# Issue-order rework of the DLRM tower loop, with gram evacuation split between ScalarE and VectorE and the VectorE compress step cut in two

A Trainium2 kernel in raw Bass, reviewed for correctness before it was run.

## The reference

~~~python
import numpy as np
import jax
import jax.numpy as jnp
def _softmax(x, axis=-1):
    return jax.nn.softmax(x, axis=axis)
def _gelu(x):
    return jax.nn.gelu(x, approximate=True)
def _silu(x):
    return jax.nn.silu(x)
def _sigmoid(x):
    return jax.nn.sigmoid(x)
def _layernorm(x, axis=-1, eps=1e-05):
    m = jnp.mean(x, axis=axis, keepdims=True)
    v = jnp.var(x, axis=axis, keepdims=True)
    return (x - m) / jnp.sqrt(v + eps)
def _scatter_add(tgt, idx, src, axis=0):
    return tgt.at[idx].add(src)
def _segment_sum(src, seg, n):
    return jax.ops.segment_sum(src, seg, n)
kernel_name = 'mk_dlrm_tower_d1_rec_r8_be10d7'
def setup_inputs(seed: int=0):
    np.random.seed(seed)
    _w = jnp.asarray
    def _rec_inputs():
        import jax
        import jax.numpy as jnp
        _tk = jax.random.key(seed)
        ids = jnp.stack([jax.random.randint(jax.random.fold_in(_tk, 200 + f), (2048,), 0, v, jnp.int32) for f, v in enumerate([125000, 1000, 12500, 12500, 12500, 12500, 12500, 12500, 12500, 1250, 12500, 12500, 1000, 1000, 1000, 1250, 1000, 1000, 1000, 1250, 1000, 1250, 1000, 1000, 1000, 1000])], axis=1)
        tbl_0 = 0.05 * jax.random.normal(jax.random.fold_in(_tk, 500 + 0), (125000, 128), jnp.float32)
        tbl_1 = 0.05 * jax.random.normal(jax.random.fold_in(_tk, 500 + 1), (1000, 128), jnp.float32)
        tbl_2 = 0.05 * jax.random.normal(jax.random.fold_in(_tk, 500 + 2), (12500, 128), jnp.float32)
        tbl_3 = 0.05 * jax.random.normal(jax.random.fold_in(_tk, 500 + 3), (12500, 128), jnp.float32)
        tbl_4 = 0.05 * jax.random.normal(jax.random.fold_in(_tk, 500 + 4), (12500, 128), jnp.float32)
        tbl_5 = 0.05 * jax.random.normal(jax.random.fold_in(_tk, 500 + 5), (12500, 128), jnp.float32)
        tbl_6 = 0.05 * jax.random.normal(jax.random.fold_in(_tk, 500 + 6), (12500, 128), jnp.float32)
        tbl_7 = 0.05 * jax.random.normal(jax.random.fold_in(_tk, 500 + 7), (12500, 128), jnp.float32)
        tbl_8 = 0.05 * jax.random.normal(jax.random.fold_in(_tk, 500 + 8), (12500, 128), jnp.float32)
        tbl_9 = 0.05 * jax.random.normal(jax.random.fold_in(_tk, 500 + 9), (1250, 128), jnp.float32)
        tbl_10 = 0.05 * jax.random.normal(jax.random.fold_in(_tk, 500 + 10), (12500, 128), jnp.float32)
        tbl_11 = 0.05 * jax.random.normal(jax.random.fold_in(_tk, 500 + 11), (12500, 128), jnp.float32)
        tbl_12 = 0.05 * jax.random.normal(jax.random.fold_in(_tk, 500 + 12), (1000, 128), jnp.float32)
        tbl_13 = 0.05 * jax.random.normal(jax.random.fold_in(_tk, 500 + 13), (1000, 128), jnp.float32)
        tbl_14 = 0.05 * jax.random.normal(jax.random.fold_in(_tk, 500 + 14), (1000, 128), jnp.float32)
        tbl_15 = 0.05 * jax.random.normal(jax.random.fold_in(_tk, 500 + 15), (1250, 128), jnp.float32)
        tbl_16 = 0.05 * jax.random.normal(jax.random.fold_in(_tk, 500 + 16), (1000, 128), jnp.float32)
        tbl_17 = 0.05 * jax.random.normal(jax.random.fold_in(_tk, 500 + 17), (1000, 128), jnp.float32)
        tbl_18 = 0.05 * jax.random.normal(jax.random.fold_in(_tk, 500 + 18), (1000, 128), jnp.float32)
        tbl_19 = 0.05 * jax.random.normal(jax.random.fold_in(_tk, 500 + 19), (1250, 128), jnp.float32)
        tbl_20 = 0.05 * jax.random.normal(jax.random.fold_in(_tk, 500 + 20), (1000, 128), jnp.float32)
        tbl_21 = 0.05 * jax.random.normal(jax.random.fold_in(_tk, 500 + 21), (1250, 128), jnp.float32)
        tbl_22 = 0.05 * jax.random.normal(jax.random.fold_in(_tk, 500 + 22), (1000, 128), jnp.float32)
        tbl_23 = 0.05 * jax.random.normal(jax.random.fold_in(_tk, 500 + 23), (1000, 128), jnp.float32)
        tbl_24 = 0.05 * jax.random.normal(jax.random.fold_in(_tk, 500 + 24), (1000, 128), jnp.float32)
        tbl_25 = 0.05 * jax.random.normal(jax.random.fold_in(_tk, 500 + 25), (1000, 128), jnp.float32)
        _rk = jax.random.fold_in(_tk, 7)
        r_dense_x = -0.000514642 + 1.00011 * jax.random.normal(jax.random.fold_in(_rk, 101), (2048, 128), jnp.float32)
        W_top1 = 0.0456912 * jax.random.normal(jax.random.fold_in(_tk, 801), (479, 512), jnp.float32)
        W_top2 = 0.0441942 * jax.random.normal(jax.random.fold_in(_tk, 802), (512, 256), jnp.float32)
        W_top3 = 0.0625 * jax.random.normal(jax.random.fold_in(_tk, 803), (256, 1), jnp.float32)
        b_top1 = jnp.zeros((512,), jnp.float32)
        b_top2 = jnp.zeros((256,), jnp.float32)
        return (r_dense_x, ids, tbl_0, tbl_1, tbl_2, tbl_3, tbl_4, tbl_5, tbl_6, tbl_7, tbl_8, tbl_9, tbl_10, tbl_11, tbl_12, tbl_13, tbl_14, tbl_15, tbl_16, tbl_17, tbl_18, tbl_19, tbl_20, tbl_21, tbl_22, tbl_23, tbl_24, tbl_25, W_top1, b_top1, W_top2, b_top2, W_top3)
    r_dense_x, ids, tbl_0, tbl_1, tbl_2, tbl_3, tbl_4, tbl_5, tbl_6, tbl_7, tbl_8, tbl_9, tbl_10, tbl_11, tbl_12, tbl_13, tbl_14, tbl_15, tbl_16, tbl_17, tbl_18, tbl_19, tbl_20, tbl_21, tbl_22, tbl_23, tbl_24, tbl_25, W_top1, b_top1, W_top2, b_top2, W_top3 = _rec_inputs()
    def _L0_rec_setup():
        import jax, jax.numpy as jnp
        import numpy as np
        F = 26
        D = 128
        B = 2048
        _TRIU_I, _TRIU_J = np.triu_indices(F + 1, k=1)
        _TRIU_I = jnp.asarray(_TRIU_I)
        _TRIU_J = jnp.asarray(_TRIU_J)
        key = jax.random.key(seed)
        k1, k2 = jax.random.split(key)
        sparse_x = jax.random.normal(k1, (B, F, D), dtype=jnp.float32)
        dense_x = jax.random.normal(k2, (B, D), dtype=jnp.float32)
        return {'sparse_x': sparse_x, 'dense_x': dense_x}
    _L0_rec_all = _L0_rec_setup()
    _L0_rec_in = {k: v for k, v in _L0_rec_all.items() if k in ()}
    del _L0_rec_all
    return {'r_dense_x': r_dense_x, 'ids': ids, 'tbl_0': tbl_0, 'tbl_1': tbl_1, 'tbl_2': tbl_2, 'tbl_3': tbl_3, 'tbl_4': tbl_4, 'tbl_5': tbl_5, 'tbl_6': tbl_6, 'tbl_7': tbl_7, 'tbl_8': tbl_8, 'tbl_9': tbl_9, 'tbl_10': tbl_10, 'tbl_11': tbl_11, 'tbl_12': tbl_12, 'tbl_13': tbl_13, 'tbl_14': tbl_14, 'tbl_15': tbl_15, 'tbl_16': tbl_16, 'tbl_17': tbl_17, 'tbl_18': tbl_18, 'tbl_19': tbl_19, 'tbl_20': tbl_20, 'tbl_21': tbl_21, 'tbl_22': tbl_22, 'tbl_23': tbl_23, 'tbl_24': tbl_24, 'tbl_25': tbl_25, 'W_top1': W_top1, 'b_top1': b_top1, 'W_top2': W_top2, 'b_top2': b_top2, 'W_top3': W_top3}
def reference(r_dense_x, ids, tbl_0, tbl_1, tbl_2, tbl_3, tbl_4, tbl_5, tbl_6, tbl_7, tbl_8, tbl_9, tbl_10, tbl_11, tbl_12, tbl_13, tbl_14, tbl_15, tbl_16, tbl_17, tbl_18, tbl_19, tbl_20, tbl_21, tbl_22, tbl_23, tbl_24, tbl_25, W_top1, b_top1, W_top2, b_top2, W_top3):
    import jax
    import jax.numpy as jnp
    def _L0_rec_ref(sparse_x, dense_x):
        import jax, jax.numpy as jnp
        import numpy as np
        F = 26
        D = 128
        B = 2048
        _TRIU_I, _TRIU_J = np.triu_indices(F + 1, k=1)
        _TRIU_I = jnp.asarray(_TRIU_I)
        _TRIU_J = jnp.asarray(_TRIU_J)
        combined = jnp.concatenate([sparse_x, dense_x[:, None, :]], axis=1)
        interact = jnp.einsum('bfd,bgd->bfg', combined, combined)
        return interact[:, _TRIU_I, _TRIU_J]
    e = jnp.stack([tbl_0[ids[:, 0]], tbl_1[ids[:, 1]], tbl_2[ids[:, 2]], tbl_3[ids[:, 3]], tbl_4[ids[:, 4]], tbl_5[ids[:, 5]], tbl_6[ids[:, 6]], tbl_7[ids[:, 7]], tbl_8[ids[:, 8]], tbl_9[ids[:, 9]], tbl_10[ids[:, 10]], tbl_11[ids[:, 11]], tbl_12[ids[:, 12]], tbl_13[ids[:, 13]], tbl_14[ids[:, 14]], tbl_15[ids[:, 15]], tbl_16[ids[:, 16]], tbl_17[ids[:, 17]], tbl_18[ids[:, 18]], tbl_19[ids[:, 19]], tbl_20[ids[:, 20]], tbl_21[ids[:, 21]], tbl_22[ids[:, 22]], tbl_23[ids[:, 23]], tbl_24[ids[:, 24]], tbl_25[ids[:, 25]]], axis=1)
    z = _L0_rec_ref(e, r_dense_x)
    z = z.reshape(z.shape[0], -1)
    h = jnp.concatenate([z, r_dense_x], axis=1)
    h = jnp.maximum(h @ W_top1 + b_top1, 0.0)
    h = jnp.maximum(h @ W_top2 + b_top2, 0.0)
    y = h @ W_top3
    return y
_drawn_inputs = setup_inputs
def setup_inputs(seed=0):
    import zlib
    import numpy as np
    out = dict(_drawn_inputs(seed))
    spreads = {'b_top1': (0.0, 0.1), 'b_top2': (0.0, 0.1)}
    factors = {}
    for name, (base, spread) in spreads.items():
        noise = np.random.default_rng([zlib.crc32(name.encode()), seed]).standard_normal(out[name].shape)
        drawn = base * np.exp(spread * noise) if base else spread * noise
        out[name] = jnp.asarray(drawn.astype(out[name].dtype))
    for name, factor in factors.items():
        out[name] = (out[name] * factor).astype(out[name].dtype)
    return out
~~~

## The kernel before

This version passed the check below.

~~~python
from contextlib import ExitStack
import concourse.bass as bass
from concourse import mybir
ALU = mybir.AluOpType
ACT = mybir.ActivationFunctionType
F32 = mybir.dt.float32
F32R = mybir.dt.float32r
I32 = mybir.dt.int32
P = 128
SPARSE = 26
FEATS = SPARSE + 1
FPAD = 32
GSLOTS = FEATS + 1
GCOLS = 2 * GSLOTS - 2
LOW0 = GSLOTS - 1
D = 128
TILE = 128
TPI = 2
NB = TILE * TPI
QUADS = TILE // 4
STEPS = 8
QPS = QUADS // STEPS
GSN = TPI * STEPS
PICKED = [1, 12, 13, 14, 16, 17, 18, 20]
GATHERED = [f for f in range(SPARSE) if f not in PICKED]
NP_, NGA = len(PICKED), len(GATHERED)
SLOTS = GATHERED + [SPARSE] + PICKED
ROWS, CHUNKS = 125, 8
OH_BUFS = 2
HALF = len(PICKED) // 2
T_GROUPS = [range(g, min(g + 4, NGA + 1)) for g in range(0, NGA + 1, 4)]
NT = len(T_GROUPS)
NTURNS = TPI * NT
NGROUPS = NP_ + NTURNS
ORDER = [
    ("pick", 0), ("turn", 0, 0), ("pick", 1), ("turn", 0, 1), ("pick", 2), ("turn", 0, 2), ("pairs", 1),
    ("pick", 3), ("turn", 0, 3), ("pick", 4), ("turn", 0, 4), ("pick", 5), ("turn", 1, 0),
    ("pick", 6), ("turn", 1, 1), ("pick", 7), ("turn", 1, 2), ("layer", 0),
    ("gram", 0, 0), ("gram", 0, 1), ("turn", 1, 3), ("layer", 1), ("gram", 0, 2), ("gram", 0, 3), ("turn", 1, 4), ("layer", 2),
    ("gram", 0, 4), ("gram", 0, 5), ("layer", 3), ("gram", 0, 6), ("gram", 0, 7), ("layer", 4),
    ("gram", 1, 0), ("gram", 1, 1), ("layer", 5), ("gram", 1, 2), ("gram", 1, 3), ("layer", 6),
    ("gram", 1, 4), ("gram", 1, 5), ("pairs", 0), ("gram", 1, 6), ("gram", 1, 7),
]
CONVERT_AT = ("pick", 4)
BANKED = [e for e in ORDER if e[0] in ("pick", "turn")]
TURNS = [e for e in ORDER if e[0] == "turn"]
assert NP_ % 2 == 0 and NGROUPS % 2 == 0 and len(BANKED) == NGROUPS
def steps(first):
    return [e for e in ORDER if not (first and (e[0] == "layer" or e == ("pairs", 1)))]
def group(*what):
    return BANKED.index(what)
def turned(t):
    return group("turn", t, NT - 1) + 1
def pair_blocks():
    return [
        (1, 0, 0, 16, 16, 11),
        (1, 0, 0, 8, 8, 8),
        (1, 0, 16, 8, 24, 3),
        (3, 8, 0, 4, 4, 4),
        (6, 4, 0, 2, 2, 2),
        (1, 0, 24, 2, 26, 1),
        (13, 2, 0, 1, 1, 1),
    ]
def pair_order():
    def row(f, g):
        f, g = sorted((SLOTS[f], SLOTS[g]))
        return f * (FEATS - 1) - f * (f - 1) // 2 + g - f - 1
    return [row(f0 + n * step + r, g0 + n * step + c)
            for blocks, step, f0, rows, g0, cols in pair_blocks()
            for n in range(blocks) for r in range(rows) for c in range(cols)]
NPAIRS = FEATS * (FEATS - 1) // 2
KC = 4
ZPAD = (KC - 1) * P
def dlrm_tower(nc, dense_x, ids, picked_ids, tables, w1_pairs, w1_dense, b1, w2, b2, w3, out):
    B = dense_x.shape[0]
    ITERS = B // NB
    H1 = w1_pairs.shape[1]
    H2 = w2.shape[1]
    O1, O2 = H1 // P, H2 // P
    with ExitStack() as ctx:
        def sb(name, shape, dt=F32):
            return ctx.enter_context(nc.sbuf_tensor(name, shape, dt))
        def sem(name):
            return ctx.enter_context(nc.semaphore(name))
        idx = [sb(f"idx{t}", [P, SPARSE], I32) for t in range(TPI)]
        emb = [sb(f"emb{t}", [P, NGA + 1, D]) for t in range(TPI)]
        HIGH, LOW = 0, 1
        embT = sb("embT", [P, TPI, QUADS, 2, 4, FPAD], F32R)
        table_hi = sb("table_hi", [P, NP_, CHUNKS, D], F32R)
        table_lo = sb("table_lo", [P, NP_, CHUNKS, D], F32R)
        pids = sb("pids", [P, NP_, NB], I32)
        pidf = pids.bitcast(F32)
        onehot = [sb(f"onehot{k}", [P, CHUNKS, NB], F32R) for k in range(OH_BUFS)]
        row_int = sb("row_int", [P, 1], I32)
        row0 = sb("row0", [P, 1])
        dense = [sb(f"dense{t}", [P, D]) for t in range(TPI)]
        grams = sb("grams", [P, 2, GCOLS, FPAD])
        gram = grams[:, 0]
        gramT = grams[:, 1]
        z = sb("z", [P, ZPAD])
        zT = sb("zT", [P, KC, NB])
        h1T = sb("h1T", [P, O1, NB])
        h2T = zT[:, 0:O2, :]
        y_row = h1T[0:1, 0, :]
        w1_sb = sb("w1_sb", [P, KC, H1])
        w2_sb = sb("w2_sb", [P, O1, H2])
        small = sb("small", [P, O2 + O1 + O2])
        w3_sb, b1_sb, b2_sb = small[:, 0:O2], small[:, O2:O2 + O1], small[:, O2 + O1:O2 + O1 + O2]
        ident = sb("ident", [P, P])
        staged = [buf[0:ROWS, at:at + CHUNKS * D] for buf, size in (
            (grams.rearrange("p r x f -> p (r x f)"), 2 * GCOLS * FPAD), (zT.rearrange("p c b -> p (c b)"), KC * NB),
            (h1T.rearrange("p c b -> p (c b)"), O1 * NB), (w1_sb.rearrange("p c n -> p (c n)"), KC * H1),
            (w2_sb.rearrange("p c n -> p (c n)"), O1 * H2))
            for at in range(0, size - CHUNKS * D + 1, CHUNKS * D)][:NP_]
        assert len(staged) == NP_
        group_ps = [ctx.enter_context(nc.psum_tensor(f"group_ps{k}", [P, 512], F32)) for k in range(2)]
        gram_ps = [ctx.enter_context(nc.psum_tensor(f"gram_ps{k}", [P, 2, 512], F32)) for k in range(2)]
        mlp_ps = ctx.enter_context(nc.psum_tensor("mlp_ps", [P, 1024], F32))
        s_weights = sem("s_weights")
        s_zero = sem("s_zero")
        s_zpad = sem("s_zpad")
        s_ident0 = sem("s_ident0")
        s_ident = sem("s_ident")
        s_rows = sem("s_rows")
        s_row0 = sem("s_row0")
        s_staged = [sem(f"s_staged{k}") for k in range(NP_)]
        s_hi = sem("s_hi")
        s_lo = sem("s_lo")
        s_pids = [sem(f"s_pids{h}") for h in range(2)]
        s_pidf = [sem(f"s_pidf{h}") for h in range(2)]
        s_onehot = sem("s_onehot")
        s_ids = [sem(f"s_ids{t}") for t in range(TPI)]
        s_dense = [sem(f"s_dense{t}") for t in range(TPI)]
        s_dense1 = [sem(f"s_dense1{t}") for t in range(TPI)]
        s_gathered = [sem(f"s_gathered{t}") for t in range(TPI)]
        s_gathering = sem("s_gathering")
        s_group = sem("s_group")
        s_out = sem("s_out")
        s_low = sem("s_low")
        s_gram = sem("s_gram")
        s_gout = sem("s_gout")
        s_gramT = sem("s_gramT")
        s_sum = sem("s_sum")
        s_z = sem("s_z")
        s_zt = sem("s_zt")
        s_zT = sem("s_zT")
        s_h1 = sem("s_h1")
        s_h1T = sem("s_h1T")
        s_h2 = sem("s_h2")
        s_h2T = sem("s_h2T")
        s_y = sem("s_y")
        s_yrow = sem("s_yrow")
        s_stored = sem("s_stored")
        ids_t = ids.rearrange("(n p) f -> n p f", p=TILE)
        dense_t = dense_x.rearrange("(n p) d -> n p d", p=TILE)
        out_t = out.rearrange("(n a b) o -> n a (b o)", a=1, b=NB)
        WEIGHT_LOADS = 7
        block = ctx.enter_context(nc.Block())
        @block.sync
        def _(sp):
            def load_ids(i, t):
                sp.dma_start(idx[t][:], ids_t[i * TPI + t]).then_inc(s_ids[t], 16)
            def load_dense(i, t):
                sp.dma_start(emb[t][:, NGA, :], dense_t[i * TPI + t]).then_inc(s_dense[t], 16)
            def load_dense1(i, t):
                sp.dma_start(dense[t][:], dense_t[i * TPI + t]).then_inc(s_dense1[t], 16)
            def load_pids(i, h):
                part = slice(h * HALF, (h + 1) * HALF)
                sp.dma_start(pids[:, part, :], picked_ids[i][part].partition_broadcast(P)).then_inc(s_pids[h], 16)
            def store(i):
                sp.wait_ge(s_yrow, i + 1)
                sp.dma_start(out_t[i], y_row[:]).then_inc(s_stored, 16)
            load_ids(0, 0)
            load_ids(0, 1)
            load_pids(0, 0)
            load_pids(0, 1)
            for k, f in enumerate(PICKED):
                rows = tables[f].rearrange("(p c) d -> p (c d)", c=CHUNKS)
                for p0, p1 in ((0, ROWS // 16 * 16), (ROWS // 16 * 16, ROWS)):
                    sp.dma_start(staged[k][p0:p1, :], rows[p0:p1]).then_inc(s_staged[k], 16)
            load_dense(0, 0)
            load_dense(0, 1)
            sp.wait_ge(s_zero, 2)
            sp.dma_start(w1_sb[:, 0:KC - 2, :],
                         w1_pairs[0:(KC - 2) * P].rearrange("(c p) n -> p c n", p=P)).then_inc(s_weights, 16)
            sp.dma_start(w1_sb[0:NPAIRS - (KC - 2) * P, KC - 2, :], w1_pairs[(KC - 2) * P:NPAIRS]).then_inc(s_weights, 16)
            sp.dma_start(w1_sb[:, KC - 1, :], w1_dense).then_inc(s_weights, 16)
            sp.dma_start(w2_sb[:], w2.rearrange("(c p) n -> p c n", p=P)).then_inc(s_weights, 16)
            with nc.allow_non_contiguous_dma(reason="small vectors"):
                sp.dma_start(w3_sb, w3.rearrange("(c p) n -> p (c n)", p=P)).then_inc(s_weights, 16)
                sp.dma_start(b1_sb, b1.rearrange("(c p) -> p c", p=P)).then_inc(s_weights, 16)
                sp.dma_start(b2_sb, b2.rearrange("(c p) -> p c", p=P)).then_inc(s_weights, 16)
            def alongside(i, first):
                sp.wait_ge(s_gathered[0], i * (16 * NGA) + 16 * NGA)
                load_ids(i + 1, 0)
                if not first:
                    sp.wait_ge(s_zt, i * TPI - 1)
                    load_dense1(i, 0)
                sp.wait_ge(s_onehot, i * NP_ + HALF)
                load_pids(i + 1, 0)
                if not first:
                    sp.wait_ge(s_zt, i * TPI)
                    load_dense1(i, 1)
                sp.wait_ge(s_group, i * NGROUPS + turned(0))
                load_dense(i + 1, 0)
                sp.wait_ge(s_gathered[1], i * (16 * NGA) + 16 * NGA)
                load_ids(i + 1, 1)
                sp.wait_ge(s_onehot, i * NP_ + NP_)
                load_pids(i + 1, 1)
                sp.wait_ge(s_group, i * NGROUPS + turned(1))
                load_dense(i + 1, 1)
                if not first:
                    store(i - 1)
            for t in range(TPI):
                load_dense1(0, t)
            alongside(0, True)
            with sp.Fori(1, ITERS - 1) as i:
                alongside(i, False)
            for t in range(TPI):
                sp.wait_ge(s_zt, (ITERS - 2) * TPI + t + 1)
                load_dense1(ITERS - 1, t)
            store(ITERS - 2)
            store(ITERS - 1)
            sp.wait_ge(s_stored, 16 * ITERS)
        @block.gpsimd
        def _(pool):
            nc.gpsimd.iota(row_int[:], pattern=[[0, 1]], base=0, channel_multiplier=-CHUNKS).then_inc(s_rows, 1)
            nc.gpsimd.memset(ident[:], 0.0).then_inc(s_ident0, 1)
            pool.wait_ge(s_ident0, 1)
            nc.gpsimd.affine_select(out=ident[:], in_=ident[:], compare_op=ALU.not_equal, fill=1.0, base=0,
                                    pattern=[[-1, P]], channel_multiplier=1).then_inc(s_ident, 1)
            def gathers(i, first):
                for t in range(TPI):
                    pool.wait_ge(s_ids[t], i * 16 + 16)
                    if not first:
                        pool.wait_ge(s_group, i * NGROUPS + (turned(t) - NGROUPS))
                    pool.sem_inc(s_gathering, 1)
                    for n, f in enumerate(GATHERED):
                        nc.gpsimd.indirect_dma_start(
                            out=emb[t][:, n, :], out_offset=None, in_=tables[f],
                            in_offset=bass.IndirectOffsetOnAxis(ap=idx[t][:, f:f + 1], axis=0),
                        ).then_inc(s_gathered[t], 16)
            gathers(0, True)
            with pool.Fori(1, ITERS) as i:
                gathers(i, False)
        @block.tensor
        def _(pe):
            pe.wait_ge(s_ident, 1)
            def wait_bank(i, n, first):
                before = BANKED[n - 2]
                if first and n < 2:
                    return
                if before[0] == "turn":
                    pe.wait_ge(s_low, i * NTURNS + (TURNS.index(before) + 1 - (NTURNS if n < 2 else 0)))
                else:
                    pe.wait_ge(s_out, i * NGROUPS + (n - 1))
            def pick(i, k, first):
                n = group("pick", k)
                wait_bank(i, n, first)
                if first:
                    pe.wait_ge(s_lo, k + 1)
                pe.wait_ge(s_onehot, i * NP_ + k + 1)
                for r, part in enumerate((table_hi, table_lo)):
                    for c in range(CHUNKS):
                        mm = pe.matmul(group_ps[n % 2][:, r * NB:(r + 1) * NB], part[0:ROWS, k, c, :],
                                       onehot[k % OH_BUFS][0:ROWS, c, :], start=(c == 0), stop=(c == CHUNKS - 1))
                mm.then_inc(s_group, 1)
            def turn(i, t, g, first):
                n = group("turn", t, g)
                if g == 0:
                    pe.wait_ge(s_gathered[t], i * (16 * NGA) + 16 * NGA)
                    pe.wait_ge(s_dense[t], i * 16 + 16)
                wait_bank(i, n, first)
                for k, f in enumerate(T_GROUPS[g]):
                    mm = pe.transpose(group_ps[n % 2][:, k * P:(k + 1) * P], emb[t][:, f, :], ident[:])
                mm.then_inc(s_group, 1)
            def gram_step(i, t, m, first):
                if m == 0:
                    pe.wait_ge(s_out, i * NGROUPS + max(turned(t), group("pick", NP_ - 1) + 1))
                    pe.wait_ge(s_low, i * NTURNS + TURNS.index(("turn", t, NT - 1)) + 1)
                n = t * STEPS + m
                if not (first and n < 2):
                    pe.wait_ge(s_gout, i * GSN + (n - 1))
                for k in range(QPS):
                    q = m * QPS + k
                    products = gram_ps[n % 2][:, k // 2, (k % 2) * 8 * GSLOTS:(k % 2 + 1) * 8 * GSLOTS]
                    mm = pe.matmul(products.rearrange("p (s r g) -> p r s g", s=4, r=2),
                                   embT[:, t, q, HIGH].rearrange("d s f -> d (s f)"),
                                   embT[:, t, q, :, :, 0:GSLOTS], start=True, stop=True)
                mm.then_inc(s_gram, 1)
            def pairs(i, t):
                pe.wait_ge(s_z, i * TPI + t + 1)
                if t > 0:
                    pe.wait_ge(s_zT, i * TPI + t)
                pe.wait_ge(s_dense1[t], i * 16 + 16)
                for c in range(KC):
                    rows = z[:, c * P:(c + 1) * P] if c < KC - 1 else dense[t][:]
                    mm = pe.transpose(mlp_ps[:, c * P:(c + 1) * P], rows, ident[:])
                mm.then_inc(s_zt, 1)
            def layer1(i, o, first):
                if o == 0:
                    pe.wait_ge(s_zT, i * TPI + TPI)
                elif o == O1 // 2 and not first:
                    pe.wait_ge(s_yrow, i)
                for c in range(KC):
                    mm = pe.matmul(mlp_ps[:, o * NB:(o + 1) * NB], w1_sb[:, c, o * P:(o + 1) * P], zT[:, c, :],
                                   start=(c == 0), stop=(c == KC - 1))
                if o % (O1 // 2) == O1 // 2 - 1:
                    mm.then_inc(s_h1, 1)
            def layer2(i, o):
                if o == 0:
                    pe.wait_ge(s_h1T, i * 2 + 2)
                for c in range(O1):
                    mm = pe.matmul(mlp_ps[:, o * NB:(o + 1) * NB], w2_sb[:, c, o * P:(o + 1) * P], h1T[:, c, :],
                                   start=(c == 0), stop=(c == O1 - 1))
                if o == O2 - 1:
                    mm.then_inc(s_h2, 1)
            def layer3(i):
                pe.wait_ge(s_h2T, i + 1)
                for c in range(O2):
                    mm = pe.matmul(mlp_ps[0:1, 512:512 + NB], w3_sb[:, c:c + 1], h2T[:, c, :],
                                   start=(c == 0), stop=(c == O2 - 1))
                mm.then_inc(s_y, 1)
            def layer(i, part, first):
                if part < O1:
                    layer1(i, part, first)
                elif part < O1 + O2:
                    layer2(i, part - O1)
                else:
                    layer3(i)
            def iteration(i, before, first_mlp=False):
                first = before is None
                for kind, *what in steps(first):
                    if kind == "pick":
                        pick(i, *what, first)
                    elif kind == "turn":
                        turn(i, *what, first)
                    elif kind == "gram":
                        gram_step(i, *what, first)
                    elif kind == "pairs":
                        pairs(i if what == [0] else before, *what)
                    else:
                        layer(before, *what, first_mlp)
            pe.wait_ge(s_zpad, 1)
            iteration(0, None)
            pe.wait_ge(s_weights, 16 * WEIGHT_LOADS)
            iteration(1, 0, True)
            with pe.Fori(2, ITERS) as i:
                iteration(i, i - 1)
            pairs(ITERS - 1, 1)
            for part in range(O1 + O2 + 1):
                layer(ITERS - 1, part, False)
        def gram_view(s, m):
            return gram[32 * s:32 * s + FPAD, :, m * QPS:(m + 1) * QPS].rearrange("f x (h q) -> f h q x", h=2)
        def gram_block(n, s):
            return gram_ps[n % 2][32 * s:32 * s + FPAD, :, 0:16 * GSLOTS].rearrange(
                "f h (q s x) -> f s h q x", s=4, x=2 * GSLOTS)[:, s, :, :, 1:1 + GCOLS]
        def turned_slots(t, g, part):
            slots = T_GROUPS[g]
            return embT[:, t, :, part, :, slots[0]:slots[-1] + 1].rearrange("d q s f -> d f s q")
        def turned_group(t, g):
            k = len(T_GROUPS[g])
            return group_ps[group("turn", t, g) % 2][:, 0:k * P].rearrange("d (f s q) -> d f s q", f=k, s=4)
        @block.scalar
        def _(act):
            def copy(o, x):
                return nc.scalar.activation(o, x, ACT.Copy)
            def convert_ids(i, h):
                act.wait_ge(s_pids[h], i * 16 + 16)
                part = slice(h * HALF, (h + 1) * HALF)
                nc.scalar.activation(pidf[:, part, :], pids[:, part, :], ACT.Identity,
                                     bias=row0[:, 0:1]).then_inc(s_pidf[h], 1)
            act.wait_ge(s_row0, 1)
            convert_ids(0, 0)
            convert_ids(0, 1)
            for k in range(NP_):
                act.wait_ge(s_staged[k], 32)
                copy(table_hi[0:ROWS, k].rearrange("p c d -> p (c d)"), staged[k]).then_inc(s_hi, 1)
            act.wait_ge(s_zero, 2)
            def take_picked(i, k, first):
                n = group("pick", k)
                act.wait_ge(s_group, i * NGROUPS + n + 1)
                if k == 0 and not first:
                    act.wait_ge(s_gram, i * GSN)
                copy(embT.rearrange("d t q r s f -> d r s (t q) f")[:, :, :, :, NGA + 1 + k],
                     group_ps[n % 2].rearrange("d (r s x) -> d r s x", r=2, s=4)).then_inc(s_out, 1)
            def take_turned(i, t, g, first):
                act.wait_ge(s_group, i * NGROUPS + group("turn", t, g) + 1)
                if g == 0 and not first:
                    act.wait_ge(s_gram, i * GSN + (STEPS * (t + 1) - GSN))
                copy(turned_slots(t, g, HIGH), turned_group(t, g)).then_inc(s_out, 1)
            def take_gram(i, t, m, first):
                n = t * STEPS + m
                act.wait_ge(s_gram, i * GSN + n + 1)
                if m == 0 and not (first and t == 0):
                    act.wait_ge(s_gramT, i * TPI + t)
                for s in range(4):
                    last = copy(gram_view(s, m), gram_block(n, s))
                last.then_inc(s_gout, 1)
            def hidden1(i, half, first):
                act.wait_ge(s_h1, i * 2 + half + 1)
                if half == 0 and not first:
                    act.wait_ge(s_stored, i * 16)
                for o in range(half * O1 // 2, (half + 1) * O1 // 2):
                    last = nc.scalar.activation(h1T[:, o, :], mlp_ps[:, o * NB:(o + 1) * NB], ACT.Relu,
                                                bias=b1_sb[:, o:o + 1])
                last.then_inc(s_h1T, 1)
            def hidden2(i):
                act.wait_ge(s_h2, i + 1)
                for o in range(O2):
                    last = nc.scalar.activation(h2T[:, o, :], mlp_ps[:, o * NB:(o + 1) * NB], ACT.Relu,
                                                bias=b2_sb[:, o:o + 1])
                last.then_inc(s_h2T, 1)
            def y_out(i):
                act.wait_ge(s_y, i + 1)
                copy(y_row, mlp_ps[0:1, 512:512 + NB]).then_inc(s_yrow, 1)
            def layer(i, part, first):
                if part in (O1 // 2 - 1, O1 - 1):
                    hidden1(i, part // (O1 // 2), first)
                elif part == O1 + O2 - 1:
                    hidden2(i)
                elif part == O1 + O2:
                    y_out(i)
            def iteration(i, before, first_mlp=False, last=False):
                first = before is None
                if not first:
                    convert_ids(i, 1)
                for kind, *what in steps(first):
                    if kind == "pick":
                        take_picked(i, *what, first)
                    elif kind == "turn":
                        take_turned(i, *what, first)
                    elif kind == "gram":
                        take_gram(i, *what, first)
                    elif kind == "layer":
                        layer(before, *what, first_mlp)
                    if (kind, *what) == CONVERT_AT and not last:
                        convert_ids(i + 1, 0)
            iteration(0, None)
            act.wait_ge(s_weights, 16 * WEIGHT_LOADS)
            iteration(1, 0, True)
            with act.Fori(2, ITERS - 1) as i:
                iteration(i, i - 1)
            iteration(ITERS - 1, ITERS - 2, last=True)
            for part in range(O1 + O2 + 1):
                layer(ITERS - 1, part, False)
        def pair_view(column0, f_in_rows, blocks, step, f0, rows, g0, cols):
            c0, r0 = (g0, f0) if f_in_rows else (f0, g0)
            nc_, nr = (cols, rows) if f_in_rows else (rows, cols)
            at = (column0 + c0) * FPAD + r0
            flat = gramT.rearrange("p x f -> p (x f)")
            if blocks == 1:
                v = gramT[:, column0 + c0:column0 + c0 + nc_, r0:r0 + nr].rearrange("p (n x) f -> p n x f", n=1)
            else:
                size = step * (FPAD + 1)
                whole = flat[:, at:at + (blocks - 1) * size]
                v = bass.AP(tensor=whole.tensor, offset=whole.offset,
                            ap=[list(whole.ap[0]), [size, blocks], [FPAD, nc_], [1, nr]])
            return v.rearrange("p n x f -> p n f x") if f_in_rows else v
        @block.vector
        def _(dve):
            copy = nc.vector.tensor_copy
            dve.wait_ge(s_rows, 1)
            copy(row0[:], row_int[:]).then_inc(s_row0, 1)
            nc.vector.memset(z[:, NPAIRS:ZPAD], 0.0).then_inc(s_zpad, 1)
            def one_hot(i, k, first):
                if k % HALF == 0:
                    dve.wait_ge(s_pidf[k // HALF], i + 1)
                if not (first and k < OH_BUFS):
                    n = group("pick", k - OH_BUFS) if k >= OH_BUFS else group("pick", k - OH_BUFS + NP_) - NGROUPS
                    dve.wait_ge(s_group, i * NGROUPS + (n + 1))
                for c in range(CHUNKS):
                    last = nc.vector.tensor_scalar(onehot[k % OH_BUFS][0:ROWS, c, :], pidf[0:ROWS, k, :],
                                                   float(c), None, ALU.is_equal)
                last.then_inc(s_onehot, 1)
            for k in range(OH_BUFS):
                one_hot(0, k, True)
            for k in range(NP_):
                dve.wait_ge(s_hi, k + 1)
                nc.vector.tensor_tensor(table_lo[0:ROWS, k].rearrange("p c d -> p (c d)"), staged[k],
                                        table_hi[0:ROWS, k].rearrange("p c d -> p (c d)"),
                                        ALU.subtract).then_inc(s_lo, 1)
            dve.wait_ge(s_zpad, 1)
            zeros = z[:, NPAIRS:NPAIRS + FPAD - FEATS]
            zeros = bass.AP(tensor=zeros.tensor, offset=zeros.offset, ap=[
                list(zeros.ap[0]), [0, TPI * QUADS * 2 * 4], [1, FPAD - FEATS]])
            copy(embT.rearrange("d t q r s f -> d (t q r s) f")[:, :, FEATS:FPAD], zeros).then_inc(s_zero, 1)
            dve.wait_ge(s_lo, NP_)
            nc.vector.memset(w1_sb[64:P, KC - 2, :], 0.0).then_inc(s_zero, 1)
            def low_part(i, t, g):
                n = group("turn", t, g)
                dve.wait_ge(s_out, i * NGROUPS + n + 1)
                nc.vector.tensor_tensor(turned_slots(t, g, LOW), turned_group(t, g), turned_slots(t, g, HIGH),
                                        ALU.subtract).then_inc(s_low, 1)
            def compress(i, t, first):
                dve.wait_ge(s_gout, i * GSN + STEPS * (t + 1))
                if not (first and t == 0):
                    dve.wait_ge(s_z, i * TPI + t)
                nc.vector.transpose(gramT.rearrange("p x f -> p (x f)"),
                                    gram.rearrange("p x q -> p (x q)")).then_inc(s_gramT, 1)
                dve.wait_ge(s_gramT, i * TPI + t + 1)
                if not (first and t == 0):
                    dve.wait_ge(s_zt, i * TPI + t)
                for term in range(2):
                    at = 0
                    for blocks, step, f0, rows, g0, cols in pair_blocks():
                        n = blocks * rows * cols
                        pair = z[:, at:at + n].rearrange("p (n r c) -> p n r c", n=blocks, r=rows)
                        rectangle = (blocks, step, f0, rows, g0, cols)
                        if term == 0:
                            last = nc.vector.tensor_tensor(pair, pair_view(-1, True, *rectangle),
                                                           pair_view(LOW0, True, *rectangle), ALU.add)
                        else:
                            last = nc.vector.tensor_tensor(pair, pair, pair_view(LOW0, False, *rectangle), ALU.add)
                        at += n
                    if term == 0:
                        last.then_inc(s_sum, 1)
                        dve.wait_ge(s_sum, i * TPI + t + 1)
                last.then_inc(s_z, 1)
            def pairs_out(i, t, first):
                dve.wait_ge(s_zt, i * TPI + t + 1)
                if t == 0 and not first:
                    dve.wait_ge(s_y, i)
                copy(zT[:, :, t * TILE:(t + 1) * TILE],
                     mlp_ps[:, 0:KC * P].rearrange("p (c b) -> p c b", c=KC)).then_inc(s_zT, 1)
            def iteration(i, before, last=False):
                first = before is None
                for kind, *what in steps(first):
                    if kind == "pick":
                        k = what[0] + OH_BUFS
                        if k < NP_:
                            one_hot(i, k, first)
                        elif not last:
                            one_hot(i + 1, k - NP_, False)
                    elif kind == "turn":
                        low_part(i, *what)
                    elif kind == "pairs":
                        pairs_out(i if what == [0] else before, *what, first)
                    elif kind == "gram" and what[1] == STEPS - 1:
                        compress(i, what[0], first)
            iteration(0, None)
            with dve.Fori(1, ITERS - 1) as i:
                iteration(i, i - 1)
            iteration(ITERS - 1, ITERS - 2, last=True)
            pairs_out(ITERS - 1, 1, False)
def kernel(**inputs):
    import numpy as np
    import concourse.bacc as bacc
    from concourse.bass_utils import run_bass_kernel_spmd
    nc = bacc.Bacc("TRN2", target_bir_lowering=False, num_devices=1)
    w1 = np.asarray(inputs["W_top1"])
    arrays = {
        "dense_x": inputs["r_dense_x"], "ids": inputs["ids"],
        "picked_ids": np.asarray(inputs["ids"]).reshape(-1, TPI, 4, QUADS, SPARSE)[..., PICKED].transpose(
            0, 4, 2, 1, 3).reshape(-1, NP_, NB),
        **{f"tbl_{f}": inputs[f"tbl_{f}"] for f in range(SPARSE)},
        "w1_pairs": w1[np.array(pair_order())], "w1_dense": w1[NPAIRS:],
        "b1": inputs["b_top1"], "w2": inputs["W_top2"], "b2": inputs["b_top2"], "w3": inputs["W_top3"],
    }
    arrays = {k: np.ascontiguousarray(v) for k, v in arrays.items()}
    ap = {k: nc.dram_tensor(k, v.shape, mybir.dt.from_np(v.dtype), kind="ExternalInput").ap()
          for k, v in arrays.items()}
    out = nc.dram_tensor("y", (arrays["ids"].shape[0], 1), F32, kind="ExternalOutput").ap()
    dlrm_tower(nc, ap["dense_x"], ap["ids"], ap["picked_ids"], [ap[f"tbl_{f}"] for f in range(SPARSE)],
               ap["w1_pairs"], ap["w1_dense"], ap["b1"], ap["w2"], ap["b2"], ap["w3"], out)
    r = run_bass_kernel_spmd(nc, [arrays], core_ids=[0])
    return r.results[0]["y"]
~~~

## The change

The change balances the engines in the steady-state loop. VectorE takes two of the four 32-partition gram blocks per step in the first tile and one in the second, with its own semaphore `s_gout_dve`, so ScalarE is no longer the only reader of the gram banks. The compress step becomes `turn_gram` and `add_terms`, and the additions for tile 1 move into the next iteration. One-hot builds and id conversions become explicit entries of `ORDER`, so each engine meets them where its inputs are expected to be ready.

~~~diff
--- before.py
+++ after.py
@@ -32,22 +32,24 @@
 NT = len(T_GROUPS)
 NTURNS = TPI * NT
 NGROUPS = NP_ + NTURNS
 ORDER = [
-    ("pick", 0), ("turn", 0, 0), ("pick", 1), ("turn", 0, 1), ("pick", 2), ("turn", 0, 2), ("pairs", 1),
-    ("pick", 3), ("turn", 0, 3), ("pick", 4), ("turn", 0, 4), ("pick", 5), ("turn", 1, 0),
-    ("pick", 6), ("turn", 1, 1), ("pick", 7), ("turn", 1, 2), ("layer", 0),
-    ("gram", 0, 0), ("gram", 0, 1), ("turn", 1, 3), ("layer", 1), ("gram", 0, 2), ("gram", 0, 3), ("turn", 1, 4), ("layer", 2),
-    ("gram", 0, 4), ("gram", 0, 5), ("layer", 3), ("gram", 0, 6), ("gram", 0, 7), ("layer", 4),
-    ("gram", 1, 0), ("gram", 1, 1), ("layer", 5), ("gram", 1, 2), ("gram", 1, 3), ("layer", 6),
-    ("gram", 1, 4), ("gram", 1, 5), ("pairs", 0), ("gram", 1, 6), ("gram", 1, 7),
+    ("pick", 0), ("ids", 1), ("onehot", 2), ("turn", 0, 0), ("pick", 1), ("add", 1), ("onehot", 3), ("turn", 0, 1),
+    ("pick", 2), ("onehot", 4), ("turn", 0, 2), ("pick", 3), ("onehot", 5), ("turn", 0, 3), ("pairs", 1),
+    ("pick", 4), ("onehot", 6), ("turn", 0, 4), ("layer", 0), ("pick", 5), ("onehot", 7), ("turn", 1, 0),
+    ("pick", 6), ("onehot", 0), ("turn", 1, 1), ("ids", 0), ("pick", 7), ("onehot", 1), ("turn", 1, 2),
+    ("gram", 0, 0), ("gram", 0, 1), ("turn", 1, 3), ("layer", 1), ("gram", 0, 2), ("gram", 0, 3), ("turn", 1, 4),
+    ("gram", 0, 4), ("gram", 0, 5), ("layer", 2), ("gram", 0, 6), ("gram", 0, 7), ("layer", 3),
+    ("gram", 1, 0), ("gram", 1, 1), ("layer", 4), ("add", 0), ("gram", 1, 2), ("gram", 1, 3), ("layer", 5),
+    ("gram", 1, 4), ("gram", 1, 5), ("layer", 6), ("gram", 1, 6), ("gram", 1, 7), ("pairs", 0),
 ]
-CONVERT_AT = ("pick", 4)
+GRAM_SHARES = [2] * STEPS + [1] * STEPS
+NSHARES = sum(map(bool, GRAM_SHARES))
 BANKED = [e for e in ORDER if e[0] in ("pick", "turn")]
 TURNS = [e for e in ORDER if e[0] == "turn"]
 assert NP_ % 2 == 0 and NGROUPS % 2 == 0 and len(BANKED) == NGROUPS
 def steps(first):
-    return [e for e in ORDER if not (first and (e[0] == "layer" or e == ("pairs", 1)))]
+    return [e for e in ORDER if not (first and (e[0] == "layer" or e in (("pairs", 1), ("add", 1), ("ids", 1))))]
 def group(*what):
     return BANKED.index(what)
 def turned(t):
     return group("turn", t, NT - 1) + 1
@@ -138,8 +140,9 @@
         s_out = sem("s_out")
         s_low = sem("s_low")
         s_gram = sem("s_gram")
         s_gout = sem("s_gout")
+        s_gout_dve = sem("s_gout_dve")
         s_gramT = sem("s_gramT")
         s_sum = sem("s_sum")
         s_z = sem("s_z")
         s_zt = sem("s_zt")
@@ -280,8 +283,10 @@
                     pe.wait_ge(s_low, i * NTURNS + TURNS.index(("turn", t, NT - 1)) + 1)
                 n = t * STEPS + m
                 if not (first and n < 2):
                     pe.wait_ge(s_gout, i * GSN + (n - 1))
+                    if GRAM_SHARES[(n - 2) % GSN]:
+                        pe.wait_ge(s_gout_dve, i * NSHARES + (sum(map(bool, GRAM_SHARES[:(n - 2) % GSN + 1])) - (NSHARES if n < 2 else 0)))
                 for k in range(QPS):
                     q = m * QPS + k
                     products = gram_ps[n % 2][:, k // 2, (k % 2) * 8 * GSLOTS:(k % 2 + 1) * 8 * GSLOTS]
                     mm = pe.matmul(products.rearrange("p (s r g) -> p r s g", s=4, r=2),
@@ -338,9 +343,9 @@
                     elif kind == "gram":
                         gram_step(i, *what, first)
                     elif kind == "pairs":
                         pairs(i if what == [0] else before, *what)
-                    else:
+                    elif kind == "layer":
                         layer(before, *what, first_mlp)
             pe.wait_ge(s_zpad, 1)
             iteration(0, None)
             pe.wait_ge(s_weights, 16 * WEIGHT_LOADS)
@@ -393,9 +398,9 @@
                 n = t * STEPS + m
                 act.wait_ge(s_gram, i * GSN + n + 1)
                 if m == 0 and not (first and t == 0):
                     act.wait_ge(s_gramT, i * TPI + t)
-                for s in range(4):
+                for s in range(4 - GRAM_SHARES[n]):
                     last = copy(gram_view(s, m), gram_block(n, s))
                 last.then_inc(s_gout, 1)
             def hidden1(i, half, first):
                 act.wait_ge(s_h1, i * 2 + half + 1)
@@ -422,10 +427,8 @@
                 elif part == O1 + O2:
                     y_out(i)
             def iteration(i, before, first_mlp=False, last=False):
                 first = before is None
-                if not first:
-                    convert_ids(i, 1)
                 for kind, *what in steps(first):
                     if kind == "pick":
                         take_picked(i, *what, first)
                     elif kind == "turn":
@@ -433,9 +436,11 @@
                     elif kind == "gram":
                         take_gram(i, *what, first)
                     elif kind == "layer":
                         layer(before, *what, first_mlp)
-                    if (kind, *what) == CONVERT_AT and not last:
+                    elif kind == "ids" and what == [1]:
+                        convert_ids(i, 1)
+                    elif kind == "ids" and not last:
                         convert_ids(i + 1, 0)
             iteration(0, None)
             act.wait_ge(s_weights, 16 * WEIGHT_LOADS)
             iteration(1, 0, True)
@@ -491,14 +496,24 @@
                 n = group("turn", t, g)
                 dve.wait_ge(s_out, i * NGROUPS + n + 1)
                 nc.vector.tensor_tensor(turned_slots(t, g, LOW), turned_group(t, g), turned_slots(t, g, HIGH),
                                         ALU.subtract).then_inc(s_low, 1)
-            def compress(i, t, first):
+            def take_gram_share(i, t, m, first):
+                n = t * STEPS + m
+                dve.wait_ge(s_gram, i * GSN + n + 1)
+                if m == 0 and not (first and t == 0):
+                    dve.wait_ge(s_gramT, i * TPI + t)
+                for s in range(4 - GRAM_SHARES[n], 4):
+                    last = copy(gram_view(s, m), gram_block(n, s))
+                last.then_inc(s_gout_dve, 1)
+            def turn_gram(i, t, first):
                 dve.wait_ge(s_gout, i * GSN + STEPS * (t + 1))
+                dve.wait_ge(s_gout_dve, i * NSHARES + sum(map(bool, GRAM_SHARES[:STEPS * (t + 1)])))
                 if not (first and t == 0):
                     dve.wait_ge(s_z, i * TPI + t)
                 nc.vector.transpose(gramT.rearrange("p x f -> p (x f)"),
                                     gram.rearrange("p x q -> p (x q)")).then_inc(s_gramT, 1)
+            def add_terms(i, t, first):
                 dve.wait_ge(s_gramT, i * TPI + t + 1)
                 if not (first and t == 0):
                     dve.wait_ge(s_zt, i * TPI + t)
                 for term in range(2):
@@ -525,24 +540,30 @@
                      mlp_ps[:, 0:KC * P].rearrange("p (c b) -> p c b", c=KC)).then_inc(s_zT, 1)
             def iteration(i, before, last=False):
                 first = before is None
                 for kind, *what in steps(first):
-                    if kind == "pick":
-                        k = what[0] + OH_BUFS
-                        if k < NP_:
-                            one_hot(i, k, first)
+                    if kind == "onehot":
+                        if what[0] >= OH_BUFS:
+                            one_hot(i, *what, first)
                         elif not last:
-                            one_hot(i + 1, k - NP_, False)
+                            one_hot(i + 1, *what, False)
                     elif kind == "turn":
                         low_part(i, *what)
                     elif kind == "pairs":
                         pairs_out(i if what == [0] else before, *what, first)
-                    elif kind == "gram" and what[1] == STEPS - 1:
-                        compress(i, what[0], first)
+                    elif kind == "gram":
+                        t, m = what
+                        if GRAM_SHARES[t * STEPS + m]:
+                            take_gram_share(i, t, m, first)
+                        if m == STEPS - 1:
+                            turn_gram(i, t, first)
+                    elif kind == "add":
+                        add_terms(i if what == [0] else before, *what, first)
             iteration(0, None)
             with dve.Fori(1, ITERS - 1) as i:
                 iteration(i, i - 1)
             iteration(ITERS - 1, ITERS - 2, last=True)
+            add_terms(ITERS - 1, 1, False)
             pairs_out(ITERS - 1, 1, False)
 def kernel(**inputs):
     import numpy as np
     import concourse.bacc as bacc
~~~

## The check

The check is the build for the chip, then a run in the instruction-level simulator with its race detector on. The run must end, and the outputs must be finite and agree with the reference within bounds. The ways it can end:

A. it passes
B. a data race: two accesses to the same memory (SBUF, PSUM or DRAM) that nothing orders, a PSUM bank conflict among them
C. a semaphore race: a wait that different increments can meet, or an increment or clear that is not ordered with a wait and can change what the wait sees
D. deadlock or hang: instructions wait on each other for ever, whether the build finds the cycle, the simulator stops, or the run times out
E. NaN or inf turns up in an output or on the way
F. wrong values: finite, but they differ from the reference by more than the check allows
G. a read of memory that was never written or still holds another tile's data, or an access out of bounds
H. the build refuses the kernel: no space, an operand or instruction that the hardware rules do not allow, or a check of the builder such as low-precision accumulation
I. the chip stops the program with an error

## The review, before the run

Constants: `ITERS` 8, `NGROUPS` 18, `NTURNS` 10, `GSN` 16. All `GRAM_SHARES` are nonzero, so `NSHARES` is 16. `BANKED` keeps its old sequence, so the group numbers and bank parity do not move.

**Gram PSUM, two readers (least trusted).** ScalarE copies `range(4 - GRAM_SHARES[n])` and VectorE copies `range(4 - GRAM_SHARES[n], 4)`. That is blocks 0,1 against 2,3 in tile 0, and 0-2 against 3 in tile 1. Both engines read the same two banks at once. Each block is `32 * s:32 * s + FPAD`, exactly one quadrant. The Trainium skill's PSUM page places the collision at bank × quadrant and reports different quadrants of one bank clean, so this is safe unless the check works on whole banks.

**Reuse of gram banks.** TensorE now waits on both semaphores.
- For n=2 it needs `s_gout_dve` ≥ 16i+1.
- For n=0, `(n - 2) % GSN` is 14, so the value is 15−16, or 16i−1. That is step 14 of the previous trip.
- For n=1 the value is 16i.
- The first trip skips n<2. VectorE increments once per step, on its last copy.

**`gram` and `gramT` in SBUF.**
- The copies cover all 128 partitions and all 54×32 columns.
- `turn_gram` waits on `s_gout` and on its own `s_gout_dve`, 16i+8 or 16i+16, so the same-engine read after write is fenced.
- Both writers wait on `s_gramT` ≥ 2i+t at m=0 before refilling `gram`.
- `turn_gram(i,t)` waits on `s_z` ≥ 2i+t before overwriting `gramT`.
- VectorE's first writes over the `staged` alias follow its waits on every `s_hi` and on `s_lo` ≥ 8.

**`z`.** `add_terms(i,0)` waits on `s_zt` ≥ 2i. `add_terms(before,1)` waits on 2·before+1, which is `pairs(before,0)`, last in TensorE's previous trip. The calls stay in the order (0,0),(0,1),(1,0)…, so the `s_sum` and `s_z` counts hold. The epilogue runs `add_terms(7,1)` before `pairs_out(7,1)`.

**`mlp_ps`, `zT`, `h1T`.**
- `pairs(i,0)` follows layer 6, where TensorE waited on `s_h2T`, so ScalarE has finished with the first bank.
- `pairs(i,1)` waits on `s_zT` ≥ 2i+1.
- Layer 0 waits on `s_zT` ≥ 2·before+2, and its new place is after `("pairs", 1)`.
- Layer 2 waits on `s_yrow`, and layer 4 on `s_h1T`.
- `pairs_out(i,0)` still waits on `s_y` ≥ i before writing over `h2T`.
- The `y_row` alias is held by `s_stored`.

**Ids and one-hots.** `load_pids(i+1,0)` waits on `s_onehot` ≥ 8i+4, so in-place conversion cannot overtake a reader. One-hots 0 and 1 of trip i+1 wait for picks 6 and 7 of trip i: 18i+13 and 18i+15. Trip 0 drops `("ids", 1)` because the prologue converts both halves. The last trip skips the i+1 work.

**Deadlock.** The tight place is `("onehot", 0)`, ahead of `("turn", 1, 1)` and `("ids", 0)`.
- VectorE waits there for `s_pidf[0]` ≥ i+2, which ScalarE raises only after draining turn (1,1).
- TensorE's turn (1,1) needs `s_low` for turn (1,0), already done on VectorE, so there is no cycle.
- Turn (1,2) then needs `low_part(1,1)`, which follows once the ids are converted.
- The id load stands behind waits for `s_gathered[0]`, `pairs(i-1,0)` and one-hot 3.
- `pairs(i,0)` at the end needs `add_terms(i,0)`, which VectorE reaches after gram (1,1).
- SP's `load_dense1` and `store` waits refer to events on TensorE and ScalarE that need nothing SP issues later. The final `s_dense1` waits need 128, which eight loads supply.

**Build and numerics.** VectorE's copy has three free dimensions, the same views ScalarE used, with quadrant-aligned starts and fp32 both ways. One semaphore is added, about 49 in all. TensorE's bare `else:` became `elif kind == "layer":`, so the new kinds fall through. The arithmetic is unchanged.

Chances: A 0.82, B 0.08, C 0.01, D 0.04, E 0.01, F 0.01, G 0.01, H 0.02, I 0.00.
Forecast: A.

## The result

The version passed the check.

## An earlier try

An earlier version of this change failed with a data race:

~~~text
RaceCondition: Single-core race (core 0)
WRITE(grams) without proper synchronization with prior op READ(grams) which is DVE instruction #119, but this WRITE is only synchronized with DVE instructions through #118.
Prior Instruction I-2320 : DVE StreamTranspose wait:S[s_gout_dve]>=8 out=[dt.float32@grams_set+1728:[[3456, 128], [1, 1728]]] in=[dt.float32@grams_set:[[3456, 128], [1, 1728]]]  update:S[s_gramT]++1
Current Instruction I-2322 : DVE TensorCopy wait:S[s_gram]>=9 out=[dt.float32@grams_set+331776:[[3456, 32], [1, 4], [32, 54]]] in=[dt.float32@gram_ps0_set+98473:[[1024, 32], [512, 2], [224, 2], [1, 54]]]  update:S[s_gout_dve]++1
~~~

From that version to this one:

~~~diff
--- before.py
+++ after.py
@@ -40,7 +40,7 @@
     ("gram", 0, 0), ("gram", 0, 1), ("turn", 1, 3), ("layer", 1), ("gram", 0, 2), ("gram", 0, 3), ("turn", 1, 4),
     ("gram", 0, 4), ("gram", 0, 5), ("layer", 2), ("gram", 0, 6), ("gram", 0, 7), ("layer", 3),
     ("gram", 1, 0), ("gram", 1, 1), ("layer", 4), ("add", 0), ("gram", 1, 2), ("gram", 1, 3), ("layer", 5),
-    ("gram", 1, 4), ("gram", 1, 5), ("pairs", 0), ("gram", 1, 6), ("gram", 1, 7), ("layer", 6),
+    ("gram", 1, 4), ("gram", 1, 5), ("layer", 6), ("gram", 1, 6), ("gram", 1, 7), ("pairs", 0),
 ]
 GRAM_SHARES = [2] * STEPS + [1] * STEPS
 NSHARES = sum(map(bool, GRAM_SHARES))
@@ -497,9 +497,11 @@
                 dve.wait_ge(s_out, i * NGROUPS + n + 1)
                 nc.vector.tensor_tensor(turned_slots(t, g, LOW), turned_group(t, g), turned_slots(t, g, HIGH),
                                         ALU.subtract).then_inc(s_low, 1)
-            def take_gram_share(i, t, m):
+            def take_gram_share(i, t, m, first):
                 n = t * STEPS + m
                 dve.wait_ge(s_gram, i * GSN + n + 1)
+                if m == 0 and not (first and t == 0):
+                    dve.wait_ge(s_gramT, i * TPI + t)
                 for s in range(4 - GRAM_SHARES[n], 4):
                     last = copy(gram_view(s, m), gram_block(n, s))
                 last.then_inc(s_gout_dve, 1)
@@ -551,7 +553,7 @@
                     elif kind == "gram":
                         t, m = what
                         if GRAM_SHARES[t * STEPS + m]:
-                            take_gram_share(i, t, m)
+                            take_gram_share(i, t, m, first)
                         if m == STEPS - 1:
                             turn_gram(i, t, first)
                     elif kind == "add":
~~~

## Why

**`gram`, the same-engine rewrite (the earlier try decides this).** The old `compress` ran the transpose and then went straight to `dve.wait_ge(s_gramT, i * TPI + t + 1)`. The change moves that wait into `add_terms`. `("add", 0)` stands after `("gram", 1, 0)` and `("gram", 1, 1)`, so on VectorE the first share copy of tile 1 now directly follows the transpose of tile 0.

Without a wait on `s_gramT` in `take_gram_share`, the detector refused it. The transpose waits for `s_gout_dve` ≥ 8 and the copy for `s_gram` ≥ 9, which is i=0, n=8. Its output offset 331776 / 3456 is partition 96, so this is block s=3, VectorE's only share in tile 1.

`s_gram` says that TensorE has finished the step. It says nothing about VectorE's own read of `gram`, and queue order alone did not satisfy the detector. The passing version has `dve.wait_ge(s_gramT, i * TPI + t)` at m=0, which asks for 1 here. Later steps of the tile follow that wait in VectorE's program, so one wait per tile is enough. ScalarE already had the same line in `take_gram`.

**`gram`, write then transpose.** `turn_gram` waits for `s_gout` ≥ 16i + 8(t+1) and for `s_gout_dve` at the same value, since all sixteen shares are nonzero. Dropping the second wait would leave VectorE reading its own fresh copies unfenced (not run). The Trainium skill's page "VectorE: DVE Perf Modes" says that the pipeline drain does not make such a read safe.

**Gram banks.** Each matmul step writes all four quadrants, so TensorE needs both readers finished. It waits for `s_gout` and `s_gout_dve` at 16i + n − 1, which is step n−2. An index slip in the wrap term for n < 2 would release a bank early or stall TensorE (not run).

**First bank of `mlp_ps`.** `pairs(i, 0)` writes columns 0 to 511, which `hidden2` reads. `pairs` has no wait on `s_h2T`; here `("layer", 6)` stands earlier, where `layer3` waits for it.

The earlier try had `("pairs", 0)` before `("layer", 6)`. There, the nearest gram step before it, `("gram", 1, 5)`, waits only for step 11. ScalarE finishes that step before reaching `hidden2`. By the code this was a second open race. Trip 0 runs no layers and the try stopped there, so this was not run.

**`z` and `gramT` across the trip boundary.** `add_terms(before, 1)` waits for `s_zt` ≥ 2·before + 1, the end of `pairs(before, 0)`, before it rewrites `z`. `turn_gram(i, 0)` waits for `s_z` ≥ 2i, so `gramT` is free. The epilogue supplies the last `add_terms`.

**Progress.** On VectorE `("onehot", 0)` waits for ids that ScalarE converts after turn (1,1). TensorE's turn (1,1) needs `s_low` for turn (1,0), and VectorE's `low_part` for it stands before `("onehot", 0)`. No cycle closes.

**Not settled.** The pass does not show whether ScalarE and VectorE actually read one gram bank at the same moment, or whether the check works by quadrant. It also does not show whether the layer-6 move was needed, because both edits came together.

## On a chip

ScalarE and VectorE may now read different quadrants of one PSUM bank together. The Trainium skill's page "PSUM — Partial Sum Buffer" reports such pairs clean on trn2, but this kernel on a chip was not run. Nothing shown says whether the new split and order are faster there.

## The review in hindsight

The forecast was right. The step that decided it is "Both writers wait on `s_gramT` ≥ 2i+t at m=0 before refilling `gram`": this is the wait whose absence failed the earlier try.

The review gave it one sentence and did not say why VectorE needs it after its own transpose. The reason was visible in the diff. Cutting `compress` in two took the `s_gramT` wait away from directly behind the transpose.

Least trust went to the two readers of the gram banks. They were closed correctly by counting `32 * s:32 * s + FPAD` as one quadrant. The failure that a run did show lay in the SBUF buffer next to them.

"`pairs(i,0)` follows layer 6, where TensorE waited on `s_h2T`" is also right, and names an order that the earlier try lacked.

## What to carry to other kernels

When a step is cut in two and the second half moves later, list the waits that went with it and look at what the same engine now does in between. When an engine becomes a second writer of a buffer, give it every reuse wait that the first writer had, even against its own earlier read, unless its other waits already imply it. The race detector refused a VectorE rewrite behind a VectorE read that only queue order separated. A wait on the input's producer does not by itself free the output buffer.
